# A change to a kernel

A Trainium2 kernel in raw Bass for eight cores. Each change is traced through the code before it is run; then its result is given, and at the end why.

## The inputs

From the reference program:

~~~python
kernel_name = 'mk_prb_d1_jaxref_1024_ee5abd'
def setup_inputs(seed: int = 0):
    np.random.seed(seed)
    _w = jnp.asarray
    def _L0_attn_setup():
        import jax, jax.numpy as jnp
        import numpy as np
        E = 1024
        H = 16
        D = E // H
        K = 17
        SCALE = D ** (-0.5)
        MAX_DIST = float(K // 2)
        MASK_PENALTY = 10000.0
        def _ln(x, g, b, eps=1e-05):
            mu = jnp.mean(x, axis=-1, keepdims=True)
            var = jnp.mean(jnp.square(x - mu), axis=-1, keepdims=True)
            return (x - mu) * jax.lax.rsqrt(var + eps) * g + b
        key = jax.random.key(seed)
        ks = jax.random.split(key, 6)
        def s(k, shape, std):
            return jax.random.normal(k, shape, jnp.float32) * std
        return {'x': jax.random.normal(ks[0], (4, 2048, E), jnp.float32), 'Wq': s(ks[1], (E, E), E ** (-0.5)), 'Wkv': s(ks[2], (E, 2 * E), E ** (-0.5)), 'q_g': jnp.ones((D,), jnp.float32), 'q_b': jnp.zeros((D,), jnp.float32), 'k_g': jnp.ones((D,), jnp.float32), 'k_b': jnp.zeros((D,), jnp.float32), 'Wwin': s(ks[3], (E, 2 * H), 0.1 * E ** (-0.5)), 'bwin': jnp.zeros((2 * H,), jnp.float32), 'Wout': s(ks[4], (E, E), E ** (-0.5))}
    _L0_attn_in = _L0_attn_setup()
    def _L0_ffn_setup():
        import jax, jax.numpy as jnp
        import numpy as np
        MANT_BITS = 8
        _PWL_X = jnp.linspace(-4.0, 4.0, 33, dtype=jnp.float32)
        _PWL_Y = 0.5 * _PWL_X * (1.0 + jax.lax.erf(_PWL_X / jnp.sqrt(jnp.float32(2.0))))
        def float2fix(x, mantissa_bits):
            s = jnp.float32(2.0 ** mantissa_bits)
            q = jnp.round(x * s) / s
            return x + jax.lax.stop_gradient(q - x)
        def pwlin_gelu_basic(x, mantissa_bits_in, mantissa_bits_out):
            xq = float2fix(x, mantissa_bits_in)
            y = jnp.interp(xq, _PWL_X, _PWL_Y)
            y = jnp.where(xq > 4.0, xq, jnp.where(xq < -4.0, jnp.float32(0.0), y))
            return float2fix(y, mantissa_bits_out)
        key = jax.random.key(seed)
        k_x, k_w1, k_b1, k_w2, k_b2 = jax.random.split(key, 5)
        dim, ff_dim = (1024, 4096)
        B, S = (32, 512)
        sc1 = 1.0 / np.sqrt(dim)
        sc2 = 1.0 / np.sqrt(ff_dim)
        return {'x': jax.random.normal(k_x, (B, S, dim), dtype=jnp.float32), 'w1': jax.random.uniform(k_w1, (dim, ff_dim), jnp.float32, -sc1, sc1), 'b1': jax.random.uniform(k_b1, (ff_dim,), jnp.float32, -sc1, sc1), 'w2': jax.random.uniform(k_w2, (ff_dim, dim), jnp.float32, -sc2, sc2), 'b2': jax.random.uniform(k_b2, (dim,), jnp.float32, -sc2, sc2)}
    _L0_ffn_in = _L0_ffn_setup()
    _d = {
        "L0_attn_x": _L0_attn_in["x"],
        "L0_attn_Wq": _L0_attn_in["Wq"],
        "L0_attn_Wkv": _L0_attn_in["Wkv"],
        "L0_attn_q_g": _L0_attn_in["q_g"],
        "L0_attn_q_b": _L0_attn_in["q_b"],
        "L0_attn_k_g": _L0_attn_in["k_g"],
        "L0_attn_k_b": _L0_attn_in["k_b"],
        "L0_attn_Wwin": _L0_attn_in["Wwin"],
        "L0_attn_bwin": _L0_attn_in["bwin"],
        "L0_attn_Wout": _L0_attn_in["Wout"],
        "L0_ffn_w1": _L0_ffn_in["w1"],
        "L0_ffn_b1": _L0_ffn_in["b1"],
        "L0_ffn_w2": _L0_ffn_in["w2"],
        "L0_ffn_b2": _L0_ffn_in["b2"],
    }
    _x0 = _d["L0_attn_x"]
    _d["L0_attn_x"] = jax.random.normal(jax.random.fold_in(jax.random.key(seed), 1), (4, 4096, 1024), dtype=_x0.dtype)
    del _x0
    return _d
~~~

## The kernel

This version passes the check below. Parts that the changes do not touch are left out, as marked.

~~~python
import numpy as np
import ml_dtypes
from contextlib import ExitStack
import concourse.bass as bass
import concourse.mybir as mybir
from concourse.bass_utils import run_bass_kernel_spmd
F32 = mybir.dt.float32
BF16 = mybir.dt.bfloat16
I32 = mybir.dt.int32
I16 = mybir.dt.int16
AF = mybir.ActivationFunctionType
ALU = mybir.AluOpType
AX = mybir.AxisListType
B, L, E = 4, 4096, 1024
H, D = 16, 64
F = 4096
T = 2048
NT = 16
EC = 8
FC = 32
SEC = 512
WK = 48
SB0 = 16512
NSEC = 4
_CACHE = {}
class Raw:
    def __init__(self, sem):
        self.sem, self.n = sem, 0
    def step(self, ins):
        ins.then_inc(self.sem, 1)
        self.n += 1
    def join(self, eng):
        eng.wait_ge(self.sem, self.n)
def build_nc():
    nc = bass.Bass("TRN2", target_bir_lowering=False)
    xm = nc.dram_tensor("xm", [T, E], F32, kind="ExternalInput").ap()
    xh = nc.dram_tensor("xh", [16, E], F32, kind="ExternalInput").ap()
    mskin = nc.dram_tensor("mskin", [128, 16], F32, kind="ExternalInput").ap()
    Wq = nc.dram_tensor("Wq", [E, E], F32, kind="ExternalInput").ap()
    Wkv = nc.dram_tensor("Wkv", [E, 2 * E], F32, kind="ExternalInput").ap()
    Wwin = nc.dram_tensor("Wwin", [E, 2 * H], F32, kind="ExternalInput").ap()
    Wout = nc.dram_tensor("Wout", [E, E], F32, kind="ExternalInput").ap()
    w1 = nc.dram_tensor("w1", [E, F], F32, kind="ExternalInput").ap()
    w2 = nc.dram_tensor("w2", [F, E], F32, kind="ExternalInput").ap()
    qg2 = nc.dram_tensor("qg2", [128, 1], F32, kind="ExternalInput").ap()
    qb2 = nc.dram_tensor("qb2", [128, 1], F32, kind="ExternalInput").ap()
    kg2 = nc.dram_tensor("kg2", [128, 1], F32, kind="ExternalInput").ap()
    kb2 = nc.dram_tensor("kb2", [128, 1], F32, kind="ExternalInput").ap()
    b1c = nc.dram_tensor("b1c", [128, FC], F32, kind="ExternalInput").ap()
    bwin1 = nc.dram_tensor("bwin1", [128, 2 * H], F32, kind="ExternalInput").ap()
    b2r = nc.dram_tensor("b2r", [128, E], F32, kind="ExternalInput").ap()
    out = nc.dram_tensor("out", [T, E], F32, kind="ExternalOutput").ap()
    w1b = nc.dram_tensor("w1b", [E, F], BF16, kind="Internal").ap()
    w2b = nc.dram_tensor("w2b", [F, E], BF16, kind="Internal").ap()
    res = nc.dram_tensor("res", [T, E], F32, kind="Internal").ap()
    v_s = nc.dram_tensor("v_s", [T + 16, E], BF16, kind="Internal").ap()
# ... lines 57 to 61 left out
    with ctx:
        def psalloc(name, shape, dt):
            return ctx.enter_context(nc.psum_tensor(name, shape, dt))
        def sem(name):
            return ctx.enter_context(nc.semaphore(name))
        def at(name, off, shape, dt):
            return nc.alloc_sbuf_tensor_at(name, shape, dt, offset=SB0 + off)
# ... lines 69 to 79 left out
        cR = at("cR", CONST + 2304, [128, WK], BF16)
        c25 = at("c25", CONST + 2400, [128, 1], F32)
        b1s = at("b1s", CONST + 2432, [128, FC], F32)
        PA = psalloc("PA", [128, 2048], F32)
        PT = psalloc("PT", [128, 2048], BF16)
        PB = psalloc("PB", [128, 1024], F32)
        PO = PT[:].bitcast(F32)
# ... lines 87 to 129 left out
        f_w2ld = [sem("f_w2ld%d" % i) for i in range(4)]
        f_w1mm = sem("f_w1mm")
        f_hq = sem("f_hq")
        f_ix = sem("f_ix")
        f_act = sem("f_act")
        f_dg = sem("f_dg")
        f_yq = sem("f_yq")
        f_hid = sem("f_hid")
        f_w2mm = sem("f_w2mm")
        f_womm = sem("f_womm")
        f_silu_t = sem("f_silu_t")
        f_silu = sem("f_silu")
# ... lines 142 to 149 left out
        NCONST = 9
        LO = W1A + 16384
# ... lines 152 to 157 left out
        SM = WORK + 36864
# ... lines 159 to 179 left out
        NU = 50
        def unit(i):
            if i < 12:
                return i // 4, i % 4
            if i < 48:
                return i % 3, i // 3
            return i - 47, 16
        def pair_end(b):
            return 2 * b + 1 if b < 4 else (3 * b + 1 if b < 16 else 48)
# ... lines 189 to 193 left out
        def pair_units(b):
            e = pair_end(b)
            return [e] if b == 16 else [e - 1, e]
        def rows_of(t):
            return 128 if t < NT else 16
# ... lines 199 to 201 left out
        for i in range(NU + 4):
            if i % 3 == 1 and 4 <= (i + 2) // 3 <= 16:
                ev_x[(i + 2) // 3] = n_ev
                n_ev += 1
# ... lines 206 to 209 left out
        def slot(i):
            return (PA[:, 0:1024], PA[:, 1024:2048], PB[:, 0:1024])[i % 3]
        def tslot(e):
            return PT[:, (e % 2) * 1024:(e % 2 + 1) * 1024]
        def heads(t, np_):
            return t[0:np_, :].rearrange("p (h d) -> p h d", d=D)
        with nc.Block(no_gpsimd_drain=True) as blk:
            @blk.sync
            def _(sync):
                def x_load(t):
                    if t >= 3:
                        sync.wait_ge(x_n, t - 2)
                    if t < NT:
                        sync.dma_start(out=xr[t % 3][:], in_=xm[t * 128:(t + 1) * 128, :]).then_inc(x_ld[t % 3], 16)
                    else:
                        sync.dma_start(out=xr[t % 3][0:16, :], in_=xh).then_inc(x_ld[t % 3], 16)
                for t in range(7):
                    x_load(t)
                for i in range(NU):
                    p, t = unit(i)
                    if i % 3 == 0 and 4 <= i // 3 + 1 <= 13:
                        x_load(i // 3 + 4)
                    if p == 2:
                        vs = vst[t % 2]
                        sync.wait_ge(p_silu, i + 1)
                        if t < NT:
                            sync.dma_start(out=v_s[8 + t * 128:8 + (t + 1) * 128, :], in_=vs[:]).then_inc(v_st[t % 2], 16)
                        else:
                            sync.dma_start(out=v_s[0:8, :], in_=vs[0:8, :]).then_inc(v_st[t % 2], 16)
                            sync.dma_start(out=v_s[T + 8:T + 16, :], in_=vs[8:16, :]).then_inc(v_st[t % 2], 16)
                sync.wait_ge(v_st[0], 16 * 10)
                sync.wait_ge(v_st[1], 16 * 8)
            @blk.gpsimd
            def _(gp):
                gp.dma_start(out=wq[:].rearrange("p (kc j) -> p kc j", j=E),
                             in_=Wq.rearrange("(kc p) j -> p kc j", p=128)).then_inc(s_w[0], 16)
                gp.dma_start(out=wk[:].rearrange("p (kc j) -> p kc j", j=E),
                             in_=Wkv.rearrange("(kc p) j -> p kc j", p=128)[:, :, 0:E]).then_inc(s_w[1], 16)
                gp.dma_start(out=wv[:].rearrange("p (kc j) -> p kc j", j=E),
                             in_=Wkv.rearrange("(kc p) j -> p kc j", p=128)[:, :, E:2 * E]).then_inc(s_w[2], 16)
                gp.dma_start(out=wwinb[:].rearrange("p (kc j) -> p kc j", j=2 * H),
                             in_=Wwin.rearrange("(kc p) j -> p kc j", p=128)).then_inc(s_wwin, 16)
                gp.dma_start(out=w1b, in_=w1).then_inc(s_w1b, 16)
                gp.dma_start(out=w2b, in_=w2).then_inc(s_w2b, 16)
                gp.memset(c25[:], 0.25)
                gp.memset(cep[:], 1e-5).then_inc(s_set, 1)
                for b in range(17):
                    gp.wait_ge(p_var, b + 1)
                    for k, u in enumerate(pair_units(b)):
                        np_ = rows_of(unit(u)[1])
                        s = heads(sv[ln_of[u] % 4], np_)
                        m = bmean[b % 2][0:np_, 16 * k:16 * k + 16]
                        gp.tensor_tensor(s, s, m.unsqueeze(2).broadcast_to([np_, H, D]), ALU.subtract).then_inc(p_c, 1)
            @blk.vector
            def _(v):
                def x_stats(t):
                    np_ = rows_of(t)
                    xt, st = xr[t % 3][0:np_, :], xst[t % 2][0:np_, :]
                    v.wait_ge(x_ld[t % 3], 16 * (t // 3 + 1))
                    v.bn_stats(st[:, 0:6], xt[:, 0:512])
                    vraw.step(v.bn_stats(st[:, 6:12], xt[:, 512:1024]))
                    vraw.join(v)
                    v.bn_aggr(st[:, 12:14], st[:, 0:12]).then_inc(x_mv, 1)
                def x_norm(t):
                    np_ = rows_of(t)
                    v.wait_ge(x_sd, t + 1)
                    vraw.step(v.reciprocal(xrs[t % 2][0:np_, :], xsd[t % 2][0:np_, :]))
                    if t >= 2:
                        v.wait_ge(t_tr, ev_x[t - 2] + 1)
                    vraw.join(v)
                    v.tensor_scalar(xn[t % 2][0:np_, :], xr[t % 3][0:np_, :], xst[t % 2][0:np_, 12:13],
                                    xrs[t % 2][0:np_, :], ALU.subtract, ALU.mult).then_inc(x_n, 1)
                def sums(i):
                    l = ln_of[i]
                    b = l // 2
                    np_ = rows_of(unit(i)[1])
                    k = 16 * (l % 2)
                    v.wait_ge(p_silu, i + 1)
                    vraw.step(v.reduce_sum(bsum[b % 2][0:np_, k:k + 16], heads(sv[l % 4], np_), AX.X))
                    v.wait_ge(p_sq, l + 1)
                    v.reduce_sum(bssq[b % 2][0:np_, k:k + 16], heads(sq[l % 2], np_), AX.X).then_inc(p_ssq, 1)
                def variance(b):
# ... lines 292 to 295 left out
                    vraw.join(v)
                    vraw.step(v.tensor_scalar(me, bsum[b % 2][0:np_, 0:w], 1.0 / D, None, ALU.mult))
                    vraw.join(v)
                    vraw.step(v.tensor_tensor(m2, me, me, ALU.mult))
                    vraw.join(v)
                    v.wait_ge(p_ssq, min(2 * b + 2, 33))
                    v.scalar_tensor_tensor(bvar[b % 2][0:np_, 0:w], bssq[b % 2][0:np_, 0:w], 1.0 / D, m2,
                                           ALU.mult, ALU.subtract).then_inc(p_var, 1)
                def scale(b):
                    np_, w = (128, 32) if b < 16 else (16, 16)
                    v.wait_ge(p_sd, b + 1)
                    vraw.step(v.reciprocal(brs[b % 2][0:np_, 0:w], bsd[b % 2][0:np_, 0:w]))
                    vraw.join(v)
                    for k, u in enumerate(pair_units(b)):
                        l = ln_of[u]
                        v.wait_ge(p_c, l + 1)
                        if l >= 4:
                            v.wait_ge(t_tr, ev_n[pair_units((l - 4) // 2)[l % 2]] + 1)
                        r = brs[b % 2][0:np_, 16 * k:16 * k + 16].unsqueeze(2).broadcast_to([np_, H, D])
                        v.tensor_tensor(heads(nb[l % 4], np_), heads(sv[l % 4], np_), r, ALU.mult).then_inc(p_n, 1)
                x_stats(0)
                x_stats(1)
# ... lines 318 to 323 left out
                v.wait_ge(s_const, 16 * NCONST)
                v.tensor_scalar(qgs[:], qgs[:], 0.125, None, ALU.mult)
                v.tensor_scalar(qbs[:], qbs[:], 0.125, None, ALU.mult)
                v.tensor_scalar(b1s[:], b1s[:], 256.0, None, ALU.mult).then_inc(s_set, 1)
                for i in range(NU + 2):
                    if i % 3 == 0 and 4 <= i // 3 + 1 <= 16:
                        x_norm(i // 3 + 1)
                    if i - 2 in ends:
                        scale(ends[i - 2])
                    if i % 3 == 2 and 4 <= (i + 4) // 3 <= 16:
                        x_stats((i + 4) // 3)
                    if i in ln_of:
# ... lines 336 to 339 left out
                v.tensor_tensor(wtmp[:, 0:512].rearrange("p (t w) -> p t w", w=2 * H),
                                PB[:, 0:512].rearrange("p (t w) -> p t w", w=2 * H),
                                bwb[:].unsqueeze(1).broadcast_to([128, NT, 2 * H]), ALU.add).then_inc(w_in, 1)
                th = wtmp[:, 512:1024].rearrange("p (t w c a) -> p w t c a", t=NT, w=2, a=2)
                v.wait_ge(w_th, 1)
                v.tensor_scalar(width[:].rearrange("p (t a c) -> p t c a", t=NT, a=2), th[:, 0], 4.0, 4.5,
                                ALU.mult, ALU.add)
                v.tensor_scalar(nshp[:].rearrange("p (t a c) -> p t c a", t=NT, a=2), th[:, 1], -2.375, -2.625,
                                ALU.mult, ALU.add)
                v.wait_ge(t_cp, ev_n[48] + 1)
                v.tensor_tensor(kT[:].rearrange("p (kc t) -> p kc t", t=T + 16)[:, :, 0:8],
                                htmp[:].rearrange("p (kc r) -> p kc r", r=16)[:, :, 0:8],
                                mskt[:, 0:8].unsqueeze(1).broadcast_to([128, EC, 8]), ALU.mult)
                v.tensor_tensor(kT[:].rearrange("p (kc t) -> p kc t", t=T + 16)[:, :, T + 8:T + 16],
                                htmp[:].rearrange("p (kc r) -> p kc r", r=16)[:, :, 8:16],
                                mskt[:, 8:16].unsqueeze(1).broadcast_to([128, EC, 8]), ALU.mult)
            @blk.scalar
            def _(a):
                def x_dev(t):
                    np_ = rows_of(t)
                    a.wait_ge(x_mv, t + 1)
                    if t >= 2:
                        a.wait_ge(x_n, t - 1)
                    a.activation(xsd[t % 2][0:np_, :], xst[t % 2][0:np_, 13:14], AF.Sqrt, bias=cep[0:np_, :],
                                 scale=1.0).then_inc(x_sd, 1)
                def x_out(t):
                    e = ev_x[t]
                    a.wait_ge(t_tr, e + 1)
                    if t < NT:
                        a.activation(xnT[:].rearrange("p (kc t) -> p kc t", t=T)[:, :, t * 128:(t + 1) * 128],
                                     tslot(e).rearrange("p (kc t) -> p kc t", t=128), AF.Copy).then_inc(t_cp, 1)
                    else:
                        a.activation(xnhf[:], tslot(e)[:, 0:128], AF.Copy).then_inc(t_cp, 1)
                def n_out(u):
                    p, t = unit(u)
                    e = ev_n[u]
                    a.wait_ge(t_tr, e + 1)
                    if t == NT:
                        a.activation(htmp[:], tslot(e)[:, 0:128], AF.Identity, bias=kbs[:], scale=kgs[:]
                                     ).then_inc(t_cp, 1)
                    elif p == 0:
                        a.activation(qT[:, t * E:(t + 1) * E], tslot(e), AF.Identity, bias=qbs[:], scale=qgs[:]
                                     ).then_inc(t_cp, 1)
                    else:
                        a.activation(kT[:].rearrange("p (kc t) -> p kc t", t=T + 16)[:, :, 8 + t * 128:136 + t * 128],
                                     tslot(e).rearrange("p (kc t) -> p kc t", t=128), AF.Identity, bias=kbs[:],
                                     scale=kgs[:]).then_inc(t_cp, 1)
                for dst, src in ((cI, ident), (cR, Rmc), (qgs, qg2), (qbs, qb2), (kgs, kg2), (kbs, kb2),
                                 (b1s, b1c), (mskt, mskin), (bwb, bwin1)):
                    a.dma_start(out=dst[:], in_=src).then_inc(s_const, 16)
                a.wait_ge(s_set, 1)
# ... lines 391 to 399 left out
                for i in range(NU + 4):
# ... lines 401 to 419 left out
                    if i == NU:
                        a.wait_ge(w_in, 1)
                        araw.step(a.activation(wtmp[:, 0:512], wtmp[:, 0:512], AF.Silu))
                        araw.join(a)
                        a.activation(wtmp[:, 512:1024], wtmp[:, 0:512], AF.Tanh, scale=0.5).then_inc(w_th, 1)
                    if i - 1 in ends:
                        b = ends[i - 1]
                        np_, w = (128, 32) if b < 16 else (16, 16)
                        a.wait_ge(p_var, b + 1)
                        a.activation(bsd[b % 2][0:np_, 0:w], bvar[b % 2][0:np_, 0:w], AF.Sqrt, bias=cep[0:np_, :],
                                     scale=1.0).then_inc(p_sd, 1)
                    if i % 3 == 2 and 4 <= (i + 4) // 3 <= 16:
                        x_dev((i + 4) // 3)
                    if i % 3 == 1 and 4 <= (i + 2) // 3 <= 16:
                        x_out((i + 2) // 3)
                    if i - 3 in ends:
# ... lines 436 to 438 left out
            def _(pe):
                def transposes(e, src, np_):
                    if e >= 2:
                        pe.wait_ge(t_cp, e - 1)
                    for kc in range(EC):
                        if np_ == 128:
                            ins = pe.transpose(tslot(e)[:, kc * 128:(kc + 1) * 128], src[:, kc * 128:(kc + 1) * 128], cI[:])
                        else:
                            ins = pe.transpose(tslot(e)[:, kc * 16:(kc + 1) * 16],
                                               src[0:16, kc * 128:(kc + 1) * 128], cI[0:16, 0:16])
                    ins.then_inc(t_tr, 1)
                def x_transposes(t):
                    pe.wait_ge(x_n, t + 1)
                    transposes(ev_x[t], xn[t % 2], rows_of(t))
                pe.wait_ge(s_const, 16 * NCONST)
                for t in range(4):
                    x_transposes(t)
                for i in range(NU + 4):
                    if i % 3 == 1 and 4 <= (i + 2) // 3 <= 16:
                        x_transposes((i + 2) // 3)
                    if i < NU:
                        p, t = unit(i)
                        w = (wq, wk, wv)[p]
                        m = rows_of(t)
                        if i in (0, 4, 8):
                            pe.wait_ge(s_w[p], 16)
                        pe.wait_ge(t_cp, ev_x[t] + 1)
                        if i >= 3:
                            pe.wait_ge(p_silu, i - 2)
                        for kc in range(EC):
                            lhs = xnT[:, kc * T + t * 128:kc * T + (t + 1) * 128] if t < NT else xnhf[:, kc * 16:(kc + 1) * 16]
                            for s in range(2):
                                ins = pe.matmul(slot(i)[0:m, s * 512:(s + 1) * 512], lhs,
                                                w[:, kc * E + s * 512:kc * E + (s + 1) * 512],
                                                start=(kc == 0), stop=(kc == EC - 1))
                        ins.then_inc(p_mm, 1)
                    if i == NU:
                        pe.wait_ge(s_wwin, 16)
                        pe.wait_ge(p_silu, 48)
                        for tt in range(NT):
                            for kc in range(EC):
                                ins = pe.matmul(PB[:, tt * 32:(tt + 1) * 32], xnT[:, kc * T + tt * 128:kc * T + (tt + 1) * 128],
                                                wwinb[:, kc * 32:(kc + 1) * 32], start=(kc == 0), stop=(kc == EC - 1))
                        ins.then_inc(w_mm, 1)
                    if i - 3 in ends:
                        for u in pair_units(ends[i - 3]):
                            pe.wait_ge(p_n, ln_of[u] + 1)
                            transposes(ev_n[u], nb[ln_of[u] % 4], rows_of(unit(u)[1]))
        w1t = at("w1t", W1A, [128, EC * F], BF16)
        woA = at("woA", QT, [128, EC * 512], BF16)
        def w1_load(sync, q):
            sync.dma_start(out=w1t[:, q * 4096:(q + 1) * 4096].rearrange("p (kc f) -> p kc f", f=512),
                           in_=w1b.rearrange("(kc p) f -> p kc f", p=128)[:, :, q * 512:(q + 1) * 512]
                           ).then_inc(f_w1ld[q], 16)
# ... lines 493 to 500 left out
        def hj(t):
            return t[:].rearrange("p (h j) -> p h j", j=WK)
        def over_j(t):
            return t.unsqueeze(2).broadcast_to([128, H, WK])
        def scores(n):
            return PA[:, (n % 2) * 1024:(n % 2 + 1) * 1024]
        def ptr(n):
            return PT[:, (n % 2) * 1024:(n % 2 + 1) * 1024]
        with nc.Block() as blk:
            @blk.sync
            def _(sync):
                for n in range(NT):
                    if n >= 3:
                        sync.wait_ge(c_av, n - 2)
                    for a in range(2):
                        sync.dma_start(out=vw[n % 3][64 * a:64 * a + WK, :].rearrange("p (s d) -> p s d", s=4),
                                       in_=bass.AP(v_s.tensor, n * 128 * E + a * 512, [[E, WK], [32 * E, 4], [1, 512]])
                                       ).then_inc(c_vld[n % 3], 16)
                    if n == 2:
                        sync.wait_ge(s_w1b, 16)
                    if 2 <= n < 6:
                        w1_load(sync, n - 2)
            @blk.gpsimd
            def _(gp):
                for i in range(2):
                    gp.memset(pn[i][:], 0.0).then_inc(c_pad, 1)
                for n in range(NT):
                    if n >= 3:
                        gp.wait_ge(c_lg, n - 2)
                    hs = slice(n * H, (n + 1) * H)
                    graw.step(gp.tensor_tensor(hj(dm[n % 3]), cR[:].unsqueeze(1).broadcast_to([128, H, WK]),
                                               over_j(width[:, hs]), ALU.subtract))
                    graw.join(gp)
                    gp.tensor_tensor(hj(dm[n % 3]), hj(dm[n % 3]), over_j(nshp[:, hs]), ALU.mult).then_inc(c_arg, 1)
                    if n == 8:
                        gp.wait_ge(c_sc, 4)
                        gp.dma_start(out=woA[:].rearrange("p (kc j) -> p kc j", j=512),
                                     in_=Wout.rearrange("(kc p) j -> p kc j", p=128)[:, :, 0:512]
                                     ).then_inc(s_wo[0], 16)
            @blk.vector
            def _(v):
                v.wait_ge(c_pad, 2)
                for it in range(NT + 1):
                    n, m = it, it - 1
                    if n < NT:
                        v.wait_ge(c_sc, n + 1)
                        v.wait_ge(c_tanh, n + 1)
                        if n >= 3:
                            v.wait_ge(c_pn, n - 2)
                        v.scalar_tensor_tensor(hj(lg[n % 3]), hj(dm[n % 3]), 5e3,
                                               scores(n).rearrange("p (h j) -> p h j", j=64)[:, :, 0:WK],
                                               ALU.mult, ALU.add).then_inc(c_lg, 1)
                    if m >= 0:
                        v.wait_ge(c_exp, m + 1)
                        vraw.step(v.reduce_sum(sme[m % 2][:], hj(lg[m % 3]), AX.X))
                    if n < NT:
                        v.wait_ge(c_lg, n + 1)
                        vraw.step(v.reduce_max(nmx[n % 2][:], hj(lg[n % 3]), AX.X, negate=True))
                    if m >= 0:
                        vraw.join(v)
                        vraw.step(v.reciprocal(rsm[m % 2][:], sme[m % 2][:]))
                    if n < NT:
                        vraw.join(v)
                        v.tensor_tensor(hj(lg[n % 3]), hj(lg[n % 3]), over_j(nmx[n % 2][:]), ALU.add).then_inc(c_sh, 1)
                    if m >= 0:
                        vraw.join(v)
                        if m >= 2:
                            v.wait_ge(c_ptr, m - 1)
                        v.tensor_tensor(
                            pn[m % 2][:].rearrange("p (c a j) -> p a c j", a=2, j=64)[:, :, :, 0:WK],
                            lg[m % 3][:].rearrange("p (a c j) -> p a c j", a=2, j=WK),
                            rsm[m % 2][:].rearrange("p (a c) -> p a c", a=2).unsqueeze(3).broadcast_to([128, 2, 8, WK]),
                            ALU.mult).then_inc(c_pn, 1)
            @blk.scalar
            def _(a):
                for it in range(NT + 3):
                    if it < NT:
                        a.wait_ge(c_arg, it + 1)
                        a.activation(dm[it % 3][:], dm[it % 3][:], AF.Tanh).then_inc(c_tanh, 1)
                    n = it - 1
                    if 0 <= n < NT:
                        a.wait_ge(c_sh, n + 1)
                        a.activation(lg[n % 3][:], lg[n % 3][:], AF.Exp).then_inc(c_exp, 1)
                    n = it - 2
                    if 0 <= n < NT:
                        a.wait_ge(c_ptr, n + 1)
                        if n >= 2:
                            a.wait_ge(c_av, n - 1)
                        a.activation(pt[n % 2][:], ptr(n), AF.Copy).then_inc(c_pt, 1)
                    n = it - 3
                    if 0 <= n < NT:
                        a.wait_ge(c_av, n + 1)
                        a.activation(oT[:].rearrange("p (kc t) -> p kc t", t=T)[:, :, n * 128:(n + 1) * 128],
                                     PB[:, 0:1024].rearrange("p (kc t) -> p kc t", t=128), AF.Copy, scale=0.5).then_inc(c_o, 1)
            @blk.tensor
            def _(pe):
                for it in range(NT + 3):
                    n = it
                    if n < NT:
                        if n >= 2:
                            pe.wait_ge(c_lg, n - 1)
                        for c in range(8):
                            for sub in range(4):
                                for par in range(2):
                                    q0 = n * E + c * 128 + 32 * sub
                                    k0 = c * (T + 16) + n * 128 + 32 * sub
                                    p0 = 64 * par
                                    ins = pe.matmul(scores(n)[32 * sub:32 * sub + 32,
                                                              par * 512 + c * 64:par * 512 + c * 64 + WK],
                                                    qT[p0:p0 + 64, q0:q0 + 32], kT[p0:p0 + 64, k0:k0 + WK],
                                                    start=True, stop=True)
                        ins.then_inc(c_sc, 1)
                    n = it - 2
                    if 0 <= n < NT:
                        pe.wait_ge(c_pn, n + 1)
                        if n >= 2:
                            pe.wait_ge(c_pt, n - 1)
                        for c in range(8):
                            ins = pe.transpose(ptr(n)[:, c * 128:(c + 1) * 128], pn[n % 2][:, c * 128:(c + 1) * 128],
                                               cI[:])
                        ins.then_inc(c_ptr, 1)
                    n = it - 3
                    if 0 <= n < NT:
                        pe.wait_ge(c_pt, n + 1)
                        pe.wait_ge(c_vld[n % 3], 32 * (n // 3 + 1))
                        if n >= 1:
                            pe.wait_ge(c_o, n)
                        for ci in range(8):
                            for sub in range(4):
                                for par in range(2):
                                    c = (ci + 4 * par) % 8
                                    p0, q0 = 64 * par, c * 128 + 32 * sub
                                    v0 = sub * 512 + c * 64
                                    ins = pe.matmul(PB[p0:p0 + 64, q0:q0 + 32], vw[n % 3][p0:p0 + WK, v0:v0 + 64],
                                                    pt[n % 2][p0:p0 + WK, q0:q0 + 32], start=True, stop=True)
                        ins.then_inc(c_av, 1)
        hid = [at("hidA", QT, [128, FC * SEC], BF16), at("hidB", OT, [128, FC * SEC], BF16)]
        w2t = at("w2t", WORK, [128, 4 * 1024], BF16)
        woB = at("woB", WORK, [128, EC * 512], BF16)
        FW = WORK + 8192
        b2b = at("b2b", FW, [128, E], F32)
        att = [at("att%d" % i, FW + 4096 + 2048 * i, [128, 512], F32) for i in range(4)]
        yo = [at("yo%d" % i, FW + 4096 + 2048 * i, [128, 512], I32) for i in range(4)]
        xe = [at("xe%d" % i, FW + 12288 + 2048 * i, [128, 512], F32) for i in range(2)]
        FB = FW + 16384
        hq = [at("hq%d" % i, FB + 7168 * i, [128, 512], I32) for i in range(3)]
        hm = [at("hm%d" % i, FB + 7168 * i, [128, 512], F32) for i in range(3)]
        glo = [at("glo%d" % i, FB + 7168 * i + 2048, [128, 512], F32) for i in range(3)]
        ghi = [at("ghi%d" % i, FB + 7168 * i + 4096, [128, 512], F32) for i in range(3)]
        yq = [at("yq%d" % i, FB + 7168 * i + 4096, [128, 512], I32) for i in range(3)]
        ix = [at("ix%d" % i, FB + 7168 * i + 6144, [128, 512], I16) for i in range(3)]
        NG = FC * NSEC
        def ps2(r):
            return PA[:, r * 512:(r + 1) * 512]
        def ps1(g):
            return PB[:, (g % 2) * 512:(g % 2 + 1) * 512]
        def pso(u):
            return PO[:, (u % 2) * 512:(u % 2 + 1) * 512]
        def rows(tt):
            return slice(tt * 128, (tt + 1) * 128)
        with nc.Block() as blk:
            @blk.sync
            def _(sync):
                def x_load(u):
                    if u >= 2:
                        sync.wait_ge(f_rst[u % 2], 16 * (u // 2))
                    sync.dma_start(out=xe[u % 2][:], in_=xm[rows(u % 16), (u // 16) * 512:(u // 16 + 1) * 512]
                                   ).then_inc(f_xld[u % 2], 16)
                def r_load(e):
                    if e >= 2:
                        sync.wait_ge(f_ost[e % 2], 16 * (e // 2))
                    tt, dh = 4 * (e // 8) + e % 4, (e // 4) % 2
                    sync.dma_start(out=xe[e % 2][:], in_=res[rows(tt), dh * 512:(dh + 1) * 512]
                                   ).then_inc(f_rld[e % 2], 16)
                def o_store(e):
                    tt, dh = 4 * (e // 8) + e % 4, (e // 4) % 2
                    sync.wait_ge(f_out, e + 1)
                    sync.dma_start(out=out[rows(tt), dh * 512:(dh + 1) * 512], in_=xe[e % 2][:]
                                   ).then_inc(f_ost[e % 2], 16)
                x_load(0)
                x_load(1)
                sync.dma_start(out=b2b[:], in_=b2r).then_inc(s_b2, 16)
                for u in range(32):
                    if u < 4:
                        w1_load(sync, u + 4)
                    sync.wait_ge(f_r, u + 1)
                    sync.dma_start(out=res[rows(u % 16), (u // 16) * 512:(u // 16 + 1) * 512], in_=xe[u % 2][:]
                                   ).then_inc(f_rst[u % 2], 16)
                    if u + 2 < 32:
                        x_load(u + 2)
                sync.wait_ge(s_w2b, 16)
                sync.wait_ge(f_womm, 32)
                for c in range(128):
                    if c >= 4:
                        sync.wait_ge(f_w2mm, c - 3)
                    dh, j = (c // 16) % 2, c % 16
                    sync.dma_start(out=w2t[:, (c % 4) * 1024:(c % 4 + 1) * 1024].rearrange("p (a n) -> p a n", a=2),
                                   in_=w2b[j * 256:(j + 1) * 256, dh * 512:(dh + 1) * 512].rearrange(
                                       "(a p) n -> p a n", p=128)).then_inc(f_w2ld[c % 4], 16)
                    if c == 0:
                        sync.wait_ge(f_rst[0], 16 * 16)
                        sync.wait_ge(f_rst[1], 16 * 16)
                    if c % 16 == 10:
                        r_load(4 * (c // 16))
                        r_load(4 * (c // 16) + 1)
                    if c >= 16 and c % 16 == 6:
                        e = 4 * (c // 16 - 1)
                        o_store(e)
                        r_load(e + 2)
                        o_store(e + 1)
                        r_load(e + 3)
                    if c >= 16 and c % 16 == 7:
                        e = 4 * (c // 16 - 1)
                        o_store(e + 2)
                        o_store(e + 3)
                o_store(28)
                r_load(30)
                o_store(29)
                r_load(31)
                o_store(30)
                o_store(31)
                sync.wait_ge(f_ost[0], 16 * 16)
                sync.wait_ge(f_ost[1], 16 * 16)
            @blk.tensor
            def _(pe):
                for s in range(NSEC + 1):
                    for i in range(FC):
                        if s < NSEC:
                            g = FC * s + i
                            if s == 0 and i % 4 == 0:
                                pe.wait_ge(f_w1ld[i // 4], 16)
                            if g >= 2:
                                pe.wait_ge(f_hq, g - 1)
                            for kc in range(EC):
                                ins = pe.matmul(ps1(g), w1t[:, (i // 4) * 4096 + kc * 512 + (i % 4) * 128:(i // 4) * 4096 + kc * 512 + (i % 4 + 1) * 128],
                                                xnT[:, kc * T + s * SEC:kc * T + (s + 1) * SEC], start=(kc == 0), stop=(kc == EC - 1))
                            ins.then_inc(f_w1mm, 1)
                        if s == 0:
                            if i % 16 == 0:
                                pe.wait_ge(s_wo[i // 16], 16)
                            if i >= 2:
                                pe.wait_ge(f_silu, i - 1)
                            wo, tt = (woA, woB)[i // 16], i % 16
                            for kc in range(EC):
                                ins = pe.matmul(pso(i), oT[:, kc * T + tt * 128:kc * T + (tt + 1) * 128],
                                                wo[:, kc * 512:(kc + 1) * 512], start=(kc == 0), stop=(kc == EC - 1))
                            ins.then_inc(f_womm, 1)
                            continue
                        c = FC * (s - 1) + i
                        grp, j = c // 16, i % 16
                        pe.wait_ge(f_w2ld[c % 4], 16 * (c // 4 + 1))
                        pe.wait_ge(f_hid, min(FC * (s - 1) + 2 * j + 2, NG))
                        for a in range(2):
                            fc = 2 * j + a
                            for r in range(4):
                                if fc == 0 and grp > 0:
                                    pe.wait_ge(f_yo, 4 * (grp - 1) + r + 1)
                                ins = pe.matmul(ps2(r), hid[(s - 1) % 2][:, (31 - fc) * 512 + r * 128:(31 - fc) * 512 + (r + 1) * 128],
                                                w2t[:, (c % 4) * 1024 + a * 512:(c % 4) * 1024 + (a + 1) * 512],
                                                start=(fc == 0), stop=(fc == FC - 1))
                        ins.then_inc(f_w2mm, 1)
            @blk.vector
            def _(v):
                def slope(g):
                    v.wait_ge(f_dg, g + 1)
                    vraw.join(v)
                    vraw.step(v.scalar_tensor_tensor(ghi[g % 3][:], hm[g % 3][:], 4.0, ghi[g % 3][:], ALU.mult, ALU.mult))
                def whole(g):
                    vraw.join(v)
                    v.scalar_tensor_tensor(yq[g % 3][:], glo[g % 3][:], 256.0, ghi[g % 3][:], ALU.mult, ALU.add
                                           ).then_inc(f_yq, 1)
                v.wait_ge(s_b2, 16)
                vraw.step(v.tensor_scalar(b2b[:], b2b[:], 256.0, None, ALU.mult))
                def out_sum(e):
                    v.wait_ge(f_yo, e + 1)
                    v.wait_ge(f_rld[e % 2], 16 * (e // 2 + 1))
                    v.scalar_tensor_tensor(xe[e % 2][:], yo[e % 4][:], 1.0 / 256.0, xe[e % 2][:], ALU.mult, ALU.add
                                           ).then_inc(f_out, 1)
                for st in range(FC * (NSEC + 1) + 5):
                    s, i = st // FC, st % FC
                    g = st
                    if FC < st <= FC * (NSEC + 1) and st % 16 == 0:
                        grp = (st - FC) // 16 - 1
                        v.wait_ge(f_w2mm, 16 * (grp + 1))
                        if grp == 0:
                            vraw.join(v)
                            v.wait_ge(f_r, 32)
                        for r in range(4):
                            e = 4 * grp + r
                            if e >= 4:
                                v.wait_ge(f_out, e - 3)
                            v.scalar_tensor_tensor(yo[r][:], ps2(r), 1.0, b2b[:, (grp % 2) * 512:(grp % 2 + 1) * 512],
                                                   ALU.mult, ALU.add).then_inc(f_yo, 1)
                    if g < NG:
                        v.wait_ge(f_w1mm, g + 1)
                        if g >= 3:
                            v.wait_ge(f_act, g - 2)
                        v.tensor_scalar(hq[g % 3][:], ps1(g), 256.0, b1s[:, i:i + 1], ALU.mult, ALU.add
                                        ).then_inc(f_hq, 1)
                    if 2 <= g < NG + 2:
                        slope(g - 2)
                    if 1 <= g < NG + 1:
                        v.wait_ge(f_ix, g)
                        v.wait_ge(f_hq, g)
                        vraw.step(v.scalar_tensor_tensor(hm[(g - 1) % 3][:], ix[(g - 1) % 3][:], -64.0,
                                                         hq[(g - 1) % 3][:], ALU.mult, ALU.add))
                    if 2 <= g < NG + 2:
                        whole(g - 2)
                    if 1 <= st <= 32:
                        u = st - 1
                        v.wait_ge(f_silu_t, u + 1)
                        v.scalar_tensor_tensor(att[u % 4][:], att[u % 4][:], 1.0, pso(u), ALU.add, ALU.mult
                                               ).then_inc(f_silu, 1)
                    if st > FC + 16 and st % 16 in (1, 2, 3, 4):
                        out_sum(4 * ((st - FC) // 16 - 1) + st % 16 - 1)
            @blk.scalar
            def _(a):
                for st in range(NG + 3):
                    g = st
                    if g < NG:
                        a.wait_ge(f_hq, g + 1)
                        if g >= 3:
                            a.wait_ge(f_yq, g - 2)
                        a.activation(ix[g % 3][:], hq[g % 3][:], AF.Copy, bias=-63.0 / 128.0, scale=1.0 / 64.0
                                     ).then_inc(f_ix, 1)
                    if 3 <= g < NG + 3:
                        c = g - 3
                        s, i = c // FC, c % FC
                        a.wait_ge(f_yq, c + 1)
                        if s == 0 and i == 24:
                            a.wait_ge(f_womm, 16)
                        if s == 1 and i == 0:
                            a.wait_ge(f_womm, 32)
                        if s >= 2:
                            a.wait_ge(f_w2mm, FC * (s - 1))
                        a.activation(hid[s % 2][:, (31 - i) * 512:(32 - i) * 512], yq[c % 3][:], AF.Copy).then_inc(f_hid, 1)
                    if g < NG:
                        a.wait_ge(f_ix, g + 1)
                        a.activation(glo[g % 3][:], ix[g % 3][:], AF.Gelu, scale=0.25)
                        if g >= 3:
                            a.wait_ge(f_hid, g - 2)
                        a.activation(ghi[g % 3][:], ix[g % 3][:], AF.Gelu, bias=c25[:], scale=0.25).then_inc(f_act, 1)
                    if 1 <= st <= 32:
                        u = st - 1
                        a.wait_ge(f_womm, u + 1)
                        if u >= 4:
                            a.wait_ge(f_r, u - 3)
                        a.activation(att[u % 4][:], pso(u), AF.Tanh).then_inc(f_silu_t, 1)
            @blk.gpsimd
            def _(gp):
                gp.dma_start(out=woB[:].rearrange("p (kc j) -> p kc j", j=512),
                             in_=Wout.rearrange("(kc p) j -> p kc j", p=128)[:, :, 512:1024]).then_inc(s_wo[1], 16)
                for st in range(NG):
                    g = st
                    if 2 <= st < 34:
                        u = st - 2
                        gp.wait_ge(f_silu, u + 1)
                        gp.wait_ge(f_xld[u % 2], 16 * (u // 2 + 1))
                        gp.tensor_tensor(xe[u % 2][:], att[u % 4][:], xe[u % 2][:], ALU.add).then_inc(f_r, 1)
                    gp.wait_ge(f_act, g + 1)
                    gp.tensor_tensor(ghi[g % 3][:], ghi[g % 3][:], glo[g % 3][:], ALU.subtract).then_inc(f_dg, 1)
    return nc
def kernel(L0_attn_x, L0_attn_Wq, L0_attn_Wkv, L0_attn_q_g, L0_attn_q_b,
           L0_attn_k_g, L0_attn_k_b, L0_attn_Wwin, L0_attn_bwin, L0_attn_Wout,
           L0_ffn_w1, L0_ffn_b1, L0_ffn_w2, L0_ffn_b2):
    x = np.ascontiguousarray(np.asarray(L0_attn_x, dtype=np.float32))
    Wqv = np.ascontiguousarray(np.asarray(L0_attn_Wq, dtype=np.float32))
    Wkvv = np.ascontiguousarray(np.asarray(L0_attn_Wkv, dtype=np.float32))
    Wwinv = np.ascontiguousarray(np.asarray(L0_attn_Wwin, dtype=np.float32))
    Woutv = np.ascontiguousarray(np.asarray(L0_attn_Wout, dtype=np.float32))
    w1v = np.ascontiguousarray(np.asarray(L0_ffn_w1, dtype=np.float32))
    w2v = np.ascontiguousarray(np.asarray(L0_ffn_w2, dtype=np.float32))
    qg = np.asarray(L0_attn_q_g, np.float32)
    qb = np.asarray(L0_attn_q_b, np.float32)
    kg = np.asarray(L0_attn_k_g, np.float32)
    kb = np.asarray(L0_attn_k_b, np.float32)
    b1 = np.asarray(L0_ffn_b1, np.float32)
    bwin = np.asarray(L0_attn_bwin, np.float32)
    b2 = np.asarray(L0_ffn_b2, np.float32)
    qg2 = np.ascontiguousarray(np.tile(qg, 2)[:, None])
    qb2 = np.ascontiguousarray(np.tile(qb, 2)[:, None])
    kg2 = np.ascontiguousarray(np.tile(kg, 2)[:, None])
    kb2 = np.ascontiguousarray(np.tile(kb, 2)[:, None])
    b1c = np.ascontiguousarray(b1.reshape(FC, 128).T)
    bwin1 = np.ascontiguousarray(np.broadcast_to(bwin[None, :], (128, 2 * H)))
    b2r = np.ascontiguousarray(np.broadcast_to(b2[None, :], (128, E)))
    if "nc" not in _CACHE:
        _CACHE["nc"] = build_nc()
    nc = _CACHE["nc"]
    in_maps = []
    for c in range(8):
        b_, hc = c // 2, c % 2
        t0 = hc * T
        xmv = np.ascontiguousarray(x[b_, t0:t0 + T, :])
        xhv = np.zeros((16, E), np.float32)
        msk = np.zeros(16, np.float32)
        if t0 - 8 >= 0:
            xhv[0:8] = x[b_, t0 - 8:t0, :]
            msk[0:8] = 1.0
        if t0 + T + 8 <= L:
            xhv[8:16] = x[b_, t0 + T:t0 + T + 8, :]
            msk[8:16] = 1.0
        mskb = np.ascontiguousarray(np.broadcast_to(msk[None, :], (128, 16)))
        in_maps.append({
            "xm": xmv, "xh": xhv, "mskin": mskb,
            "Wq": Wqv, "Wkv": Wkvv, "Wwin": Wwinv, "Wout": Woutv,
            "w1": w1v, "w2": w2v,
            "qg2": qg2, "qb2": qb2, "kg2": kg2, "kb2": kb2,
            "b1c": b1c, "bwin1": bwin1, "b2r": b2r,
        })
    res = run_bass_kernel_spmd(nc, in_maps, core_ids=list(range(8)))
    o = np.empty((B, L, E), np.float32)
    for c in range(8):
        b_, hc = c // 2, c % 2
        o[b_, hc * T:(hc + 1) * T, :] = np.asarray(res.results[c]["out"])
    return o
~~~

## The check

Each version is built for the chip and then run in the instruction-level simulator with its race detector on. The run must end, and the outputs must be finite and agree with the reference within bounds. A version can fail by a data race, a semaphore race, a deadlock, NaN or inf, wrong values, a read of memory that it has not written, or a refusal by the build. The simulator fills memory that was never written with NaN and refuses most reads of bytes that still belong to an earlier tile. The race detector takes semaphore waits and drains, with what follows from them, as order. Queue order serves between TensorE's matmuls and transposes, except in the row-tile case below; on another engine it does not order a compute instruction's write after an earlier compute instruction's read, whatever the distance. It also counts as data races, when nothing orders them, two engines on one PSUM bank and 32-partition quadrant, reads included; two matmuls from different row tiles of one tiling mode into one bank and quadrant; and two Pool instructions in which different Q7 cores both read or both write the same 16 partitions, the cores being counted from each operand's start partition. A wait on an engine's compute instruction covers its earlier compute instructions. Most reads of SBUF or PSUM bytes last written under another tensor's name are refused, padding included.

## Change 1, to the kernel above

~~~diff
--- before.py
+++ after.py
@@ -761,6 +761,9 @@
                         ins.then_inc(f_w2mm, 1)
             @blk.vector
             def _(v):
+                def difference(g):
+                    v.wait_ge(f_act, g + 1)
+                    v.tensor_tensor(ghi[g % 3][:], ghi[g % 3][:], glo[g % 3][:], ALU.subtract).then_inc(f_dg, 1)
                 def slope(g):
                     v.wait_ge(f_dg, g + 1)
                     vraw.join(v)
@@ -791,20 +794,14 @@
                                 v.wait_ge(f_out, e - 3)
                             v.scalar_tensor_tensor(yo[r][:], ps2(r), 1.0, b2b[:, (grp % 2) * 512:(grp % 2 + 1) * 512],
                                                    ALU.mult, ALU.add).then_inc(f_yo, 1)
-                    if g < NG:
-                        v.wait_ge(f_w1mm, g + 1)
-                        if g >= 3:
-                            v.wait_ge(f_act, g - 2)
-                        v.tensor_scalar(hq[g % 3][:], ps1(g), 256.0, b1s[:, i:i + 1], ALU.mult, ALU.add
-                                        ).then_inc(f_hq, 1)
                     if 2 <= g < NG + 2:
-                        slope(g - 2)
+                        difference(g - 2)
                     if 1 <= g < NG + 1:
                         v.wait_ge(f_ix, g)
-                        v.wait_ge(f_hq, g)
                         vraw.step(v.scalar_tensor_tensor(hm[(g - 1) % 3][:], ix[(g - 1) % 3][:], -64.0,
                                                          hq[(g - 1) % 3][:], ALU.mult, ALU.add))
                     if 2 <= g < NG + 2:
+                        slope(g - 2)
                         whole(g - 2)
                     if 1 <= st <= 32:
                         u = st - 1
@@ -815,31 +812,26 @@
                         out_sum(4 * ((st - FC) // 16 - 1) + st % 16 - 1)
             @blk.scalar
             def _(a):
-                for st in range(NG + 3):
+                for st in range(NG + 1):
                     g = st
                     if g < NG:
-                        a.wait_ge(f_hq, g + 1)
+                        a.wait_ge(f_w1mm, g + 1)
                         if g >= 3:
                             a.wait_ge(f_yq, g - 2)
+                        a.activation(hq[g % 3][:], ps1(g), AF.Identity, bias=b1s[:, g % FC:g % FC + 1], scale=256.0
+                                     ).then_inc(f_hq, 1)
+                    if g >= 1:
+                        a.wait_ge(f_ix, g)
+                        a.activation(glo[(g - 1) % 3][:], ix[(g - 1) % 3][:], AF.Gelu, scale=0.25)
+                    if g < NG:
+                        a.wait_ge(f_hq, g + 1)
                         a.activation(ix[g % 3][:], hq[g % 3][:], AF.Copy, bias=-63.0 / 128.0, scale=1.0 / 64.0
                                      ).then_inc(f_ix, 1)
-                    if 3 <= g < NG + 3:
-                        c = g - 3
-                        s, i = c // FC, c % FC
-                        a.wait_ge(f_yq, c + 1)
-                        if s == 0 and i == 24:
-                            a.wait_ge(f_womm, 16)
-                        if s == 1 and i == 0:
-                            a.wait_ge(f_womm, 32)
-                        if s >= 2:
-                            a.wait_ge(f_w2mm, FC * (s - 1))
-                        a.activation(hid[s % 2][:, (31 - i) * 512:(32 - i) * 512], yq[c % 3][:], AF.Copy).then_inc(f_hid, 1)
-                    if g < NG:
-                        a.wait_ge(f_ix, g + 1)
-                        a.activation(glo[g % 3][:], ix[g % 3][:], AF.Gelu, scale=0.25)
-                        if g >= 3:
-                            a.wait_ge(f_hid, g - 2)
-                        a.activation(ghi[g % 3][:], ix[g % 3][:], AF.Gelu, bias=c25[:], scale=0.25).then_inc(f_act, 1)
+                    if g >= 1:
+                        if g >= 4:
+                            a.wait_ge(f_hid, g - 3)
+                        a.activation(ghi[(g - 1) % 3][:], ix[(g - 1) % 3][:], AF.Gelu, bias=c25[:], scale=0.25
+                                     ).then_inc(f_act, 1)
                     if 1 <= st <= 32:
                         u = st - 1
                         a.wait_ge(f_womm, u + 1)
@@ -857,8 +849,15 @@
                         gp.wait_ge(f_silu, u + 1)
                         gp.wait_ge(f_xld[u % 2], 16 * (u // 2 + 1))
                         gp.tensor_tensor(xe[u % 2][:], att[u % 4][:], xe[u % 2][:], ALU.add).then_inc(f_r, 1)
-                    gp.wait_ge(f_act, g + 1)
-                    gp.tensor_tensor(ghi[g % 3][:], ghi[g % 3][:], glo[g % 3][:], ALU.subtract).then_inc(f_dg, 1)
+                    gp.wait_ge(f_yq, g + 1)
+                    if g == 24:
+                        gp.wait_ge(f_womm, 16)
+                    if g == FC:
+                        gp.wait_ge(f_womm, 32)
+                    if g >= 2 * FC:
+                        gp.wait_ge(f_w2mm, FC * (g // FC - 1))
+                    gp.tensor_copy(hid[(g // FC) % 2][:, (31 - g % FC) * 512:(32 - g % FC) * 512], yq[g % 3][:]
+                                   ).then_inc(f_hid, 1)
     return nc
 def kernel(L0_attn_x, L0_attn_Wq, L0_attn_Wkv, L0_attn_q_g, L0_attn_q_b,
            L0_attn_k_g, L0_attn_k_b, L0_attn_Wwin, L0_attn_bwin, L0_attn_Wout,
~~~

### Trace

1. The hunks, in order.
 - Vector gains `difference(g)`: waits `f_act`, reads `ghi`/`glo`, writes `ghi`, increments `f_dg`.
 - Vector loses the `hq` write (`f_w1mm`, `f_act` waits, `f_hq` increment) and the `f_hq` wait before `hm`. `slope(g-2)` moves behind `hm`.
 - Scalar's loop shrinks to `range(NG + 1)`. It gains `hq` from PB with `b1s` as bias, runs `glo`/`ghi` for chunk g-1, and loses the `hid` copy.
 - Pool loses the subtraction and gains the `hid` copy, with waits on `f_yq`, `f_womm` and `f_w2mm` and the increment of `f_hid`.

2. Are the new operands legal? Scalar reads `ps1(g)`, one fp32 PSUM bank, and writes int32 to SBUF; the Trainium skill allows ScalarE PSUM reads. The bias `b1s[:, g % FC:g % FC + 1]` is a [128,1] fp32 operand, written in the first block by name `b1s`. Pool's `tensor_copy` takes `yq` and `hid`, both SBUF, so the ban on Pool in PSUM is not touched. Vector's `difference` has two SBUF inputs, both starting at partition 0.

3. Is PB kept free of a bank conflict? PE waits `f_hq >= g-1` before chunk g, so `hq(g-2)` on the same bank is complete; scalar waits `f_w1mm >= g+1`. For g=2, PE waits 1, which is `hq(0)`. The banks alternate, so scalar on bank 1 and PE on bank 0 do not meet.

4. Are the triple buffers safe?
 - `hq(g)` overwrites slot g-3. `f_yq >= g-2` means `whole(g-3)` is done, which follows `slope(g-3)` by `vraw.join`, and that follows `hm(g-3)` and `ix(g-3)`. For g=3 the value is 1.
 - `ix(g)` overwrites what `ghi(g-3)` read: `whole(g-3)` follows `difference(g-3)`, which waited `f_act >= g-2`. Closed.
 - `glo(g-1)` overwrites `glo(g-4)`, read by `whole(g-4)`; `f_yq >= g-2` covers it. At st=128 the wait made at st=127 (125) covers `whole(124)`.
 - `ghi(g-1)` overwrites `yq(g-4)`, read by Pool; `f_hid >= g-3` covers it, 125 at st=128.
 - `hm` reads `hq` after `f_ix >= g`; `ix(g-1)` itself follows a wait `f_hq >= g`, so the dropped wait is implied.
 - `slope` waits `f_dg` and joins `vraw`, so both `ghi` and `hm` have landed.

5. Is `hid` protected on Pool? For section 0, chunk 24 writes slot 7, bytes 7168 to 8192 of QT, the first inside `woA`; `f_womm >= 16` stands there. Chunk 32 starts `hidB` over `oT`; `f_womm >= 32` stands there. Chunk 64 waits `f_w2mm >= 32`. Each semaphore still has one incrementing engine: `f_hid` Pool, `f_hq` scalar, `f_dg` vector.

6. Do the first trips progress? Scalar st=0 does `hq(0)`, `ix(0)`. St=1 needs `f_w1mm >= 2`, then does `hq(1)`, `glo(0)`, `ix(1)`, `ghi(0)` and `tanh(0)`. Vector st=1 does `hm(0)` and `att(0)`. Vector st=2 needs `f_act >= 1` and `f_ix >= 2`, both given by scalar st=1, and makes `f_yq` 1. Pool st=0 waits for that 1. So Pool's chunk g now follows vector st=g+2, whereas the removed wait `gp.wait_ge(f_act, g + 1)` was met by scalar's own trip g. Pool has become later.

7. Does that lateness meet anything at the passage from section 0 to section 1? PE at s=1, i=0 issues w1 chunk g=32 and then c=0, with `pe.wait_ge(f_w2ld[c % 4], 16 * (c // 4 + 1))`, that is `f_w2ld[0] >= 16`. Chunk g=33 comes only at i=1, behind that wait on the PE queue.

8. Who raises `f_w2ld[0]`? Sync, after its loop over u in 0..31 with `sync.wait_ge(f_r, u + 1)`, hence after `f_r >= 32`. Addition u=31 is on Pool in trip st=33 (`u = st - 2`). Pool reaches st=33 only after finishing st=32, whose tail is `gp.wait_ge(f_yq, g + 1)`, that is `f_yq >= 33`.

9. Who raises `f_yq` to 33? `whole(32)`, at vector st=34. There `difference(32)` waits `f_act >= 33`, and `hm(33)` waits `f_ix >= 34`.
 - `f_act` 33 is `ghi(32)`, which the new scalar code issues in trip st=33.
 - That trip begins with `a.wait_ge(f_w1mm, g + 1)`, that is `f_w1mm >= 34`.
 - The 34th increment is w1 chunk g=33, which by step 7 sits behind PE's wait on `f_w2ld[0]`.

10. Is the circle closed for certain? PE c=0 waits on sync's load; the load waits on Pool's `f_r` 32; Pool waits on `f_yq` 33; vector waits on scalar's `f_act` 33; scalar waits on PE chunk 33. Could another path give any of these? `f_w2ld[0]` has only sync's w2 loads, and its first is c=0, after the u loop. `f_r` has one incrementing line. `f_yq` has only `whole`. `f_act` 33 has no earlier issue, since `ghi(g-1)` lies under trip g. No path remains.

11. How did the earlier order escape it? Pool's st=32 needed `f_act >= 33`, and `ghi(32)` then sat in scalar trip 32, which needed only `hq(32)` from chunk 32, issued before c=0. Its other waits there, `f_yq >= 30` and `f_hid >= 30`, lie behind. The one-chunk shift of `ghi` together with Pool's wait on `yq` makes the difference.

12. Remaining places: the last trips match in count (`f_act` 128 from scalar st=128, `f_yq` 128 at vector st=129, Pool trip 127). They are not reached. The unprinted part of `variance` lies in the first block and bears on none of this.

13. Weighing: no unordered access, bank conflict or unwritten read appeared in steps 2 to 5. The wait circle of steps 7 to 10 depends on no timing and holds on every schedule at the start of section 1, well before any output store. The forecast is that all five engines come to rest there and the run does not end.

Verdict before the run: it deadlocks (chance of passing: 3 in 100).

### Result

The version deadlocked.

~~~text
DeadlockException: Deadlock detected!
simulate(): machine quiescent with 5 timeline(s) still parked — deadlock:
  Core 0: DVE waits for ACT, ACT waits for PE, PE waits for SP, SP waits for PL, PL waits for DVE.
  Core 0: DVE is stuck at I-9292 (EventSemaphore, just before kernel.py:766): f_act (Sem165) is 32 and must be >= 33. ACT I-10709 (Activation, kernel.py:833) would add 1, but comes 8 instructions after I-10701, where ACT is stuck; 95 more instructions would add to it.
  Core 0: ACT is stuck at I-10701 (EventSemaphore, just before kernel.py:821): f_w1mm (Sem162) is 33 and must be >= 34. PE I-6789 (Matmult, kernel.py:735) would add 1, but comes 18 instructions after I-6771, where PE is stuck; 94 more instructions would add to it.
  Core 0: PE is stuck at I-6771 (EventSemaphore, just before kernel.py:758): f_w2ld0 (Sem158) is 0 and must be >= 16. SP I-5796 (DMACopy, kernel.py:697) would add 16, but comes 4 instructions after I-5792, where SP is stuck; 31 more instructions would add to it.
  Core 0: SP is stuck at I-5792 (EventSemaphore, just before kernel.py:687): f_r (Sem173) is 31 and must be >= 32. PL I-11726 (TensorTensor, kernel.py:851) would add 1, but comes 5 instructions after I-11721, where PL is stuck.
  Core 0: PL is stuck at I-11721 (EventSemaphore, just before kernel.py:859): f_yq (Sem167) is 32 and must be >= 33. DVE I-9300 (TensorScalarPtr, kernel.py:773) would add 1, but comes 8 instructions after I-9292, where DVE is stuck; 95 more instructions would add to it.
~~~

## Trying a fix

Steps 7 to 10 found this circle: DVE lacks `f_act` 33, ACT `f_w1mm` 34, PE `f_w2ld0` 16, SP `f_r` 32 and PL `f_yq` 33. The repair must issue Pool's addition u=31 before `hid` copy 32; one trip earlier suffices and keeps all moved work.

~~~diff
--- before.py
+++ after.py
@@ -845,6 +845,6 @@
                 for st in range(NG):
                     g = st
-                    if 2 <= st < 34:
-                        u = st - 2
+                    if 1 <= st < 33:
+                        u = st - 1
                         gp.wait_ge(f_silu, u + 1)
                         gp.wait_ge(f_xld[u % 2], 16 * (u // 2 + 1))
~~~

Addition u=31 then follows only `f_yq >= 32`. That needs `ghi(31)` and `ix(32)`, both in scalar trip 32, fed by w1 chunk 32, which PE issues before c=0. The new risk is an earlier wait on `f_silu`: Pool trip st needs vector trip st, which needs no later Pool trip. All 32 additions remain, and buffer waits count additions rather than trips. A later fault hidden by the deadlock, such as a rounding difference in Pool's copy, remains possible but unlikely. Chance of passing: 88 in 100.

The patched version passed the check.

The pass confirms that the circle is gone and no second fault lay behind it; the patched version was not run on a chip. The patch cures the fault and gives up nothing. Two phrases of the try are too strong. "must issue": issuing w1 chunk 33 ahead of PE's wait for c=0 would also break the circle. "follows only": addition 31 also waits for `f_silu` 32 and `f_xld[1]` 256, both free of c=0.

## Why change 1 failed

A wait that can be satisfied only through an operation queued behind it never ends. The rule follows from in-order queues, since neither Pool nor PE passes over a wait. Before the change, Pool's wait ahead of addition 31 reached back only to `ghi(32)` and PE chunk 32, which stands in front of c=0.

A chip would hang as well. The waits are ordinary instructions in the queues, and the Trainium skill's page "Debugging Trainium Hangs" names an unsatisfiable set of semaphore waits as a cause of hangs (not run).

The trace in hindsight. The forecast was right. Steps 8 and 9 decided it, and step 10 closes the circle. The last sentence of step 11 is too narrow, for it reads as if the shift of `ghi` and Pool's wait were both needed. Pool's wait on `f_yq` 33 closes the circle by itself, since `hm(33)`, which needs `f_ix` 34 and so PE chunk 33, stands before `whole(32)` on vector. The deadlocked run did not reach the later sections that steps 3 to 5 treat. The patched version keeps the vector and scalar lines of those steps, and Pool's copy with its waits, and it passed through all sections.

To carry over. When work moves to another engine or a later trip, follow each in-order queue across phase changes: for every operation queued behind the new wait, check whether that wait's producer needs, through other engines, that same operation.
